# A change to a kernel

A Trainium2 kernel in raw Bass. Each change is traced through the code before it is run; then its result is given, and at the end why.

## The inputs

From the reference program:

~~~python
kernel_name = 'mk_xattn_ffn_d1_seqx_r4_ab06d1'
~~~

The reference program's inputs, by name, type and shape:

~~~text
x: float32 [4, 1024, 256]
ctx_1024: float32 [4, 64, 256]
mask_Bx1xSxS2_ik1: int32 [4, 1, 1024, 64]
L0_xattn_Wq: float32 [256, 256]
L0_xattn_bq: float32 [256]
L0_xattn_Wk: float32 [256, 16]
L0_xattn_bk: float32 [16]
L0_xattn_Wv: float32 [256, 16]
L0_xattn_bv: float32 [16]
L0_xattn_Wo: float32 [256, 256]
L0_xattn_bo: float32 [256]
L0_ffn_mix_kernel: float32 [3, 256]
L0_ffn_W1: float32 [9, 256, 64]
L0_ffn_b1: float32 [9, 64]
L0_ffn_W2: float32 [9, 64, 256]
L0_ffn_b2: float32 [9, 256]
L0_ffn_Wo1: float32 [256, 64]
L0_ffn_bo1: float32 [64]
L0_ffn_Wo2: float32 [64, 9]
L0_ffn_bo2: float32 [9]
L0_ffn_gamma: float32 [256]
L0_ffn_beta: float32 [256]
~~~

## The kernel

This version passes the check below. Parts that the changes do not touch are left out, as marked.

~~~python
from contextlib import ExitStack
import numpy as np
import concourse.bass as bass
from concourse import mybir
F32 = mybir.dt.float32
F32R = mybir.dt.float32r
BF16 = mybir.dt.bfloat16
I32 = mybir.dt.int32
ALU = mybir.AluOpType
ACT = mybir.ActivationFunctionType
AX = mybir.AxisListType
P = 128
B, S, D = 4, 1024, 256
SK = 64
H, DK = 16, 16
NPATH, DM = 9, 64
CH = 512
NJ = S // CH
NT = CH // P
KD = D // P
NQ = 4
NPAIR = H // 2
NM = 5
EPS = 1e-5
MASKED = -float(2.0 ** 100)
C_ID = 0
C_D4 = C_ID + P
C_IDK = C_D4 + 4 * SK
C_SEL = C_IDK + 4 * SK
C_E = C_SEL + NQ * 4 * SK
C_BC = C_E + NPAIR * 32
C_VM = C_BC + KD * NT * P
C_IO = C_VM + 32
C_N = C_IO + NPATH
def constants():
# ... lines 36 to 38 left out
    c[:, C_ID:C_ID + P] = np.eye(P)
    c[:, C_D4:C_D4 + 4 * SK] = (r % 64) // DK == hk // SK
    c[:, C_IDK:C_IDK + 4 * SK] = r % 64 == hk % SK
    for q in range(NQ):
# ... lines 43 to 45 left out
    for m in range(KD):
        for k in range(NT):
            at = C_BC + P * (m * NT + k)
            c[:, at:at + P] = r == 32 * k + 8 * m + np.arange(P)[None, :] // DK
    c[:, C_VM:C_VM + 32] = r // 64 == np.arange(32)[None, :] // DK
    c[:, C_IO:C_IO + NPATH] = np.arange(NPATH) - NPATH
    return c
def layer_program(nc, x, ctx, mask, Wq, bq, Wk, bk, Wv, bv, Wo, bo, mixk, W1, b1, W2, b2,
                  Wo1, bo1, Wo2, bo2, gamma, beta, consts, out):
    with ExitStack() as stack:
        def sb(name, shape, dt=F32):
            return stack.enter_context(nc.sbuf_tensor(name, shape, dt))
        def sem(name):
            return stack.enter_context(nc.semaphore(name))
# ... lines 60 to 66 left out
        wo2 = sb("wo2", [P, NPATH])
        wk = sb("wk", [P, KD, DK])
        wk8 = sb("wk8", [P, KD, P])
        wv = sb("wv", [P, KD, DK])
        bqs = sb("bqs", [P, KD])
        bks = sb("bks", [P, 1])
        bvs = sb("bvs", [P, DK])
        bos, gms, bts = sb("bos", [P, D]), sb("gms", [P, D]), sb("bts", [P, D])
        b1s = sb("b1s", [P, NM])
# ... lines 76 to 79 left out
        halfneg = sb("halfneg", [P, NT])
        khi = sb("khi", [P, B, SK], F32R)
        klo = sb("klo", [P, B, SK])
        krep = sb("krep", [P, B, SK])
        vall = sb("vall", [P, B, DK])
        kmh = sb("kmh", [P, 2, 4 * SK], F32R)
        kml = sb("kml", [P, 2, 4 * SK], F32R)
        kms = sb("kms", [P, NQ, 4 * SK], F32R)
        vd = sb("vd", [P, 2 * DK])
        def ln_buffers(n):
            return (sb(f"st{n}", [P, NT, 2, 3]), sb(f"su{n}", [P, NT, 3]), sb(f"dm{n}", [P, NT]), sb(f"mu{n}", [P, NT]),
                    sb(f"va{n}", [P, NT]), sb(f"vb{n}", [P, NT]), sb(f"ve{n}", [P, NT]), sb(f"rs{n}", [P, NT]))
# ... lines 92 to 105 left out
        ctx_in = e[0:SK, 0:2, :].rearrange("p a (b d) -> p (a b) d", d=D)
        ctxT = e[:, 2:4, :].rearrange("p c (b a s) -> p c b a s", b=B, a=2)
        rD = sb("rD", [P, P])
        osb = sb("osb", [P, KD, CH])
# ... lines 110 to 131 left out
        ps = stack.enter_context(nc.psum_tensor("ps", [P, 8, CH], F32))
# ... lines 133 to 142 left out
        s_id = sem("identity_in_bf16")
        s_setup_pe, s_setup_v = sem("setup_products"), sem("setup_copies")
        s_km = sem("score_operands_built")
        s_ln1s, s_ln1h, s_ln1p = sem("ln1_stats"), sem("ln1_halves"), sem("ln1_var_parts")
# ... lines 147 to 175 left out
        def at(b, per_row, n):
            return b * per_row + n
# ... lines 178 to 180 left out
        def halves(par):
            return (slice(0, 64), slice(64, 128)) if par == 0 else (slice(64, 128), slice(0, 64))
        def row_broadcast(vec, n, parts=P):
            return vec.rearrange("(o n) -> o n", o=1).broadcast_to([parts, n])
        NFA, NFV, NU = NM, NM + 3, 2 * NM + 3
        class Path:
            def __init__(self, filled, read_by_act, read_by_dve, hi_done, lo_done):
                self.s_f, self.s_fa, self.s_fv, self.s_hh, self.s_hl = filled, read_by_act, read_by_dve, hi_done, lo_done
            def count(self, b, j, per, n):
                raise NotImplementedError
            def filled(self, b, j, use):
                return self.count(b, j, NU, self.uses.index(use) + 1)
            def read_by_act(self, b, j, n):
                return self.count(b, j, NFA, n)
            def read_by_dve(self, b, j, n):
                return self.first + self.count(b, j, NFV, n)
# ... lines 197 to 200 left out
            def count(self, b, j, per, n):
                return at(b, NJ * per, j * per + n)
            def bank(self, j, use):
                return 6 + (j * NU + self.uses.index(use)) % 2
            def h(self, m, rows=slice(0, P)):
                return hs[rows, m, :]
            def selected(self, m, r):
                return hs[0:r, m, :] if m < 4 else h4s[0:r, :]
            def hi(self, m, r):
                return hmh[0:r, m, :]
            def lo(self, m, r):
                return hml[0:r, m, :]
            def x(self, k):
                return xh2f[:, k, :]
# ... lines 215 to 219 left out
            def count(self, b, j, per, n):
                return n
            def bank(self, j, use):
                return self.banks[use]
            def h(self, m, rows=slice(0, P)):
                return e[rows, m, :]
            def selected(self, m, r):
                return e[0:r, m, :] if m < 4 else e[0:r, 5, :]
            def hi(self, m, r):
                return qh[0:r, m, :] if m < 4 else xTh[0:r, 0, :]
            def lo(self, m, r):
                return ql[0:r, m, :] if m < 4 else xTl[0:r, 0, :]
            def x(self, k):
                return xh2[:, 1, k, :]
        usual, last = Usual(s_f, s_fa, s_fv, s_hh, s_hl), Last(s_lf, s_lfa, s_lfv, s_lhh, s_lhl)
        last_y = xin[:, 1]
        def rows_of(m):
            return P if m < 4 else DM + NPATH
        block = stack.enter_context(nc.Block())
        @block.sync
        def _(sp):
            def load(dst, src, s):
                sp.dma_start(dst, src).then_inc(s, 16)
# ... lines 243 to 246 left out
            def twice(rows):
                return rows.rearrange("p (o t) -> p o t", o=1).broadcast_to([rows.shape[0], 2, CH])
            def place_mask(b, j):
                sp.wait_ge(s_st, at(b, NJ * NPAIR, j * NPAIR))
                sp.wait_ge(s_mT, at(b, NJ, j + 1))
                for par in range(2):
                    _, mrow = halves(par)
                    sp.dma_start(qh[mrow, par::2, :].bitcast(F32), twice(mT[mrow, :])).then_inc(s_mrow, 16)
            def place_maxima(b, j):
                sp.wait_ge(s_nT, at(b, NJ, j + 1))
                for par in range(2):
                    r0 = halves(par)[1].start
                    sp.dma_start(ql[r0:r0 + 32, par::2, :].bitcast(F32), twice(nmT)).then_inc(s_nrow, 16)
            def next_inputs(b, j):
                sp.wait_ge(s_ln1, at(b, NJ, j + 1))
                sp.wait_ge(s_xb, at(b, NJ, j + 1))
                sp.dma_start(xin[:, j], xr[:, b + 1, j]).then_inc(s_x[j], 16)
                sp.wait_ge(s_mb, at(b, NJ, j + 1))
                sp.dma_start(min_[:, j], mr[:, b + 1, j]).then_inc(s_m[j], 16)
            def store(b, j):
                sp.wait_ge(s_yo, 1 + at(b, NJ, j + 1))
                sp.dma_start(outr[:, b, j], y[:, :, :]).then_inc(s_out[j], 16)
# ... lines 269 to 306 left out
            row(0, False, True)
            with sp.Fori(1, B - 1) as r:
                row(r, True, True)
            row(B - 1, True, False)
            store(B - 1, 0)
            for half in range(2):
                sp.wait_ge(s_lyo, half + 1)
                h = slice(2 * half, 2 * half + 2)
                sp.dma_start(outr[:, B - 1, 1, h], last_y[:, h, :]).then_inc(s_out[1], 16)
            for j in range(NJ):
                sp.wait_ge(s_out[j], 16 * B + (32 if j == NJ - 1 else 0))
        @block.tensor
        def _(pe):
            def two_pass(out_, lhs, rhs):
                for i in range(2):
                    for k in range(KD):
                        nc.tensor.matmul(out_, lhs[i](k), rhs(k), start=(i == 0 and k == 0), stop=False)
            def third_pass(out_, lhs, rhs):
                for k in range(KD):
                    mm = nc.tensor.matmul(out_, lhs(k), rhs(k), start=False, stop=(k == KD - 1))
                return mm
            def context_transposed():
                pe.wait_ge(s_ident, 16)
                pe.wait_ge(s_ctx, 16)
                for b in range(B):
                    for k in range(KD):
                        i = (k * B + b) * SK
                        mm = nc.tensor.transpose(ps[:, 3, i:i + SK], ctx_in[:, b, k * P:(k + 1) * P], ident[0:SK, 0:SK])
                mm.then_inc(s_setup_pe, 1)
            def keys_values():
                pe.wait_ge(s_setup_v, 2)
                pe.wait_ge(s_wk, 16 * WK_LOADS)
                for k in range(KD):
                    mm = nc.tensor.matmul(ps[:, 4, 0:B * SK].rearrange("p (b s) -> p b s", b=B), wk8[:, k, :],
                                          ctxT[:, k, :, 0, :], start=(k == 0), stop=(k == KD - 1))
                mm.then_inc(s_setup_pe, 1)
                for b in range(B):
                    for k in range(KD):
                        mm = nc.tensor.matmul(ps[:, 5, b * DK:(b + 1) * DK], ctxT[:, k, b, :, :], wv[:, k, :],
                                              start=(k == 0), stop=(k == KD - 1))
                mm.then_inc(s_setup_pe, 1)
            def t1(b, j, bank):
                pe.wait_ge(s_mb, at(b, NJ, j + 1))
                pe.wait_ge(s_mx, at(b, NJ * NT, j * NT))
                for k in range(NT):
                    mm = nc.tensor.transpose(ps_b[:, k * P:(k + 1) * P], mb[:, k, :, :], ident_b[:, :])
                mm.then_inc(s_mTp, 1)
                pe.wait_ge(s_ln1, at(b, NJ, j + 1))
                pe.wait_ge(s_nT, at(b, NJ, j))
                pe.wait_ge(s_ql, at(b, NJ, j))
                for c in range(KD):
                    if bank == 0:
                        pe.wait_ge(s_x2T, at(b, NJ * KD, (j - 2) * KD + c + 1))
                    for k in range(NT):
                        mm = nc.tensor.transpose(ps[:, bank + c, k * P:(k + 1) * P], xh1[:, k, c * P:(c + 1) * P], ident)
                    mm.then_inc(s_xTp, 1)
            def wq(b, j, bank):
                pe.wait_ge(s_xTl, at(b, NJ, j + 1))
                for m in range(KD):
                    ms = slice(m * P, (m + 1) * P)
                    two_pass(ps[:, bank + m, :], (lambda k: wqh[:, k, ms], lambda k: wql[:, k, ms]), lambda k: xTh[:, k, :])
                    third_pass(ps[:, bank + m, :], lambda k: wqh[:, k, ms], lambda k: xTl[:, k, :]).then_inc(s_qp, 1)
            def scores_for_max(b, j, k):
                if k == 0:
                    pe.wait_ge(s_qh, at(b, NJ, j + 1))
                    pe.wait_ge(s_mrow, at(b, 32 * NJ, 32 * (j + 1)))
                    pe.wait_ge(s_km, at(b, 3, 2))
                    pe.wait_ge(s_mT, at(b, NJ, j + 1))
# ... lines 375 to 379 left out
                for q in range(NQ):
                    bank = 2 + 2 * (k % 2) + q // 2
                    mm = nc.tensor.matmul(ps[:, bank, (q % 2) * 256:(q % 2 + 1) * 256],
                                          qh[:, q, k * P:(k + 1) * P], kmh[:, q % 2, :],
                                          start=True, stop=True)
                mm.then_inc(s_sn, 1)
            def negmax_transposed(b, j, bank, n):
                pe.wait_ge(s_nm, at(b, NJ, j + 1))
                if n:
                    pe.wait_ge(s_ql, at(b, NJ, j + 1))
                if bank == 0 and n:
                    pe.wait_ge(s_x1, at(b, 2 * NJ, 2 * j))
                for k in range(NT):
                    mm = nc.tensor.transpose(ps[0:32, bank, k * P:(k + 1) * P], nm[:, k, :].bitcast(F32), ident)
                mm.then_inc(s_nTp, 1)
            def scores_transposed(b, j, front):
# ... lines 396 to 400 left out
                for p in range(NPAIR):
                    q, c = p // 2, slice((p % 2) * P, (p % 2 + 1) * P)
                    bank = 2 + p % 4
                    if p >= 4 and p % 2 == 0:
                        pe.wait_ge(s_e, at(b, NJ * 4, j * 4 + p // 2 - 1))
                    nc.tensor.matmul(ps[:, bank, :], kmh[:, q % 2, c], qh[:, q, :], start=True, stop=False)
                    nc.tensor.matmul(ps[:, bank, :], kml[:, q % 2, c], qh[:, q, :], start=False, stop=False)
                    nc.tensor.matmul(ps[:, bank, :], kms[:, q, c], ql[:, q, :],
                                     start=False, stop=True).then_inc(s_st, 1)
            def pv(b, j, front, f):
# ... lines 411 to 415 left out
                for half in range(2):
                    pe.wait_ge(s_e, at(b, NJ * 4, j * 4 + 2 * half + 2))
                    for p in range(4):
                        mm = nc.tensor.matmul(ps[32 * p:32 * p + 32, half, :], vd[:, :], e[:, 4 * half + p, :],
                                              start=True, stop=True)
                mm.then_inc(s_o, 1)
                for p in range(NPAIR):
                    for k in range(NT):
                        mm = nc.tensor.matmul(ps[32 * k:32 * k + 32, 2, 0:P], cst[:, C_E + 32 * p:C_E + 32 * p + 32],
                                              e[:, p, k * P:(k + 1) * P], start=(p == 0), stop=(p == NPAIR - 1))
                mm.then_inc(s_dn, 1)
            def spread(b, j):
                pe.wait_ge(s_rd, at(b, NJ, j + 1))
                for c in range(KD):
                    for k in range(NT):
                        w = C_BC + (c * NT + k) * P
                        mm = nc.tensor.matmul(ps[:, 4 + c, k * P:(k + 1) * P], cst[:, w:w + P], rD[:, :],
                                              start=True, stop=True)
                mm.then_inc(s_bc, 1)
            def project_out(b, j, tiles):
                if tiles[0] == 0:
                    pe.wait_ge(s_osb, at(b, NJ, j + 1))
                    pe.wait_ge(s_oT, at(b, NJ, j + 1))
                for k in tiles:
                    for c in range(KD):
                        mm = nc.tensor.matmul(ps[:, k // 2, (k % 2) * D:(k % 2 + 1) * D], osb[:, c, k * P:(k + 1) * P],
                                              wo[:, c, :], start=(c == 0), stop=(c == KD - 1))
                mm.then_inc(s_wo, 1)
            def t2(b, j, front):
                if front:
                    pe.wait_ge(s_nT, at(b, NJ, j + 2))
                pe.wait_ge(s_ln2, at(b, NJ, j + 1))
                for c in range(KD):
                    for k in range(NT):
                        mm = nc.tensor.transpose(ps[:, c, k * P:(k + 1) * P], xh2[:, j, k, c * P:(c + 1) * P], ident)
                    mm.then_inc(s_x2p, 1)
            def take_slot(b, j, use, L):
# ... lines 453 to 474 left out
            def w1(b, j, m, L=usual):
                o = take_slot(b, j, f"h{m}", L)
                js, ms = slice(j * CH, (j + 1) * CH), slice(m * P, (m + 1) * P)
                pe.wait_ge(s_xmh, at(b, NJ * KD, (j + 1) * KD))
                two_pass(o, (lambda k: w1h[:, k, ms], lambda k: w1l[:, k, ms]), lambda k: xmh[:, k, js])
                pe.wait_ge(s_xml, at(b, NJ * KD, (j + 1) * KD))
                third_pass(o, lambda k: w1h[:, k, ms], lambda k: xml[:, k, js]).then_inc(L.s_f, 1)
            def gate(b, j, L=usual):
                o = take_slot(b, j, "gate", L)
                pe.wait_ge(L.s_fa, L.read_by_act(b, j, 1))
                for k in range(NT):
                    mm = nc.tensor.matmul(o[:, k * NPATH:(k + 1) * NPATH], thT[DM:, k * P:(k + 1) * P],
                                          wo2[DM:, :], start=True, stop=True)
                mm.then_inc(L.s_f, 1)
            def rep(b, j, m, L=usual):
# ... lines 490 to 492 left out
                for k in range(NT):
                    ks = slice(k * P, (k + 1) * P)
                    for a in range(2):
                        p = 2 * m + a
                        if p < NPATH:
                            sel = oh[:, k, p:p + 1].broadcast_to([P, DM])
                            mm = nc.tensor.matmul(o[a * DM:(a + 1) * DM, ks], sel, ident_b[:, :], start=True, stop=True)
                        else:
                            mm = nc.tensor.matmul(o[DM:DM + NPATH, ks], oh[:, k, 0:NPATH], ident_b[:, :],
                                                  start=True, stop=True)
                mm.then_inc(L.s_f, 1)
            def w2_product(b, j, i, L=usual):
                o = take_slot(b, j, ("w2a", "w2b")[i], L)
                for k in (2 * i, 2 * i + 1):
                    ks, n = slice(k * P, (k + 1) * P), 0
                    for h, w in ((L.hi, w2h), (L.hi, w2l), (L.lo, w2h)):
                        for m in range(NM):
# ... lines 510 to 514 left out
                            n += 1
                            mm = nc.tensor.matmul(o[:, (k % 2) * D:(k % 2 + 1) * D], h(m, r)[:, ks], w[0:r, m, :],
                                                  start=(n == 1), stop=(n == 3 * NM))
                mm.then_inc(L.s_f, 1)
            def step(n, front, f, after):
                fb = 0 if f else 6
                if n:
                    scores_transposed(*n, front)
                if front:
                    wq(*front, fb)
                if f:
                    w1(*f, 4)
                    w1(*f, 0)
                    w1(*f, 1)
                    gate(*f)
                if n:
                    pv(*n, front, f)
                if f:
                    w1(*f, 2)
                    w1(*f, 3)
                    rep(*f, 0)
                elif front:
                    scores_for_max(*front, 0)
                if n:
                    spread(*n)
                if f:
                    rep(*f, 1)
                if f and front:
                    scores_for_max(*front, 0)
                if f:
                    rep(*f, 2)
                if front:
                    scores_for_max(*front, 1)
                if f:
                    rep(*f, 3)
                if front:
                    scores_for_max(*front, 2)
                if n:
                    project_out(*n, (0, 1))
                if f:
                    rep(*f, 4)
                if front:
                    scores_for_max(*front, 3)
                if n:
                    project_out(*n, (2, 3))
                if f:
                    w2_product(*f, 0)
                if front:
                    negmax_transposed(*front, fb if n else 0, n)
                if f:
                    w2_product(*f, 1)
                if after and not f:
                    t1(*after, 6)
                if n:
                    t2(*n, front)
                if after and f:
                    t1(*after, 0)
            context_transposed()
            keys_values()
            pe.wait_ge(s_id, 1)
            t1(0, 0, 6)
            pe.wait_ge(s_wqh, 1)
            pe.wait_ge(s_wql, 1)
            step(None, (0, 0), None, (0, 1))
            pe.wait_ge(s_cst, 16)
            pe.wait_ge(s_wo_in, 32)
            step((0, 0), (0, 1), None, (1, 0))
            step((0, 1), (1, 0), None, (1, 1))
            for done in (s_w1h, s_w1l, s_w2h, s_w2l):
                pe.wait_ge(done, 1)
            with pe.Fori(1, B - 1) as r:
                step((r, 0), (r, 1), (r - 1, 0), (r + 1, 0))
                step((r, 1), (r + 1, 0), (r - 1, 1), (r + 1, 1))
            step((B - 1, 0), (B - 1, 1), (B - 2, 0), None)
            step((B - 1, 1), None, (B - 2, 1), None)
            f0, f1 = (B - 1, 0), (B - 1, 1)
            w1(*f0, 4)
            w1(*f0, 0)
            w1(*f0, 1)
            gate(*f0)
            w1(*f0, 2)
            w1(*f0, 3)
            rep(*f0, 0)
            rep(*f0, 1)
            w1(*f1, 4, last)
            rep(*f0, 2)
            w1(*f1, 0, last)
            rep(*f0, 3)
            w1(*f1, 1, last)
            rep(*f0, 4)
            gate(*f1, last)
# ... lines 606 to 614 left out
        def _(act):
            def load(dst, src, s):
                act.dma_start(dst, src).then_inc(s, 16)
            load(ctx_in, ctx.rearrange("b s d -> s b d"), s_ctx)
            load(wk[:, :, :], Wk.rearrange("(c p) n -> p c n", p=P), s_wk)
            load(wv[:, :, :], Wv.rearrange("(c p) n -> p c n", p=P), s_wk)
            load(bks[:, :], bk.rearrange("(h p o) -> h p o", h=1, o=1).broadcast_to([P // DK, DK, 1]), s_wk)
            load(bvs[:, :], row_broadcast(bv, DK), s_wk)
            load(wq32, Wq.rearrange("(c p) n -> p c n", p=P), s_wq)
            load(bqs[:, :], bq.rearrange("(c p) -> p c", p=P), s_wq)
            def wq_high():
                act.wait_ge(s_wq, 32)
                nc.scalar.activation(wqh[:, :, :], wq32, ACT.Copy).then_inc(s_wqh, 1)
            def split_ffn_weights():
                act.wait_ge(s_wf, 16 * WF_LOADS)
                nc.scalar.activation(w1h[:, :, :], w1_32, ACT.Copy).then_inc(s_w1h, 1)
                nc.scalar.activation(w2h[:, 0:4, :], w2_32[:, 0:4, :], ACT.Copy)
                r = DM + NPATH
                nc.scalar.activation(w2h[0:r, 4, :], w2_32[0:r, 4, :], ACT.Copy).then_inc(s_w2h, 1)
            def copies_t1(b, j, bank):
                act.wait_ge(s_mTp, at(b, NJ, j + 1))
                act.wait_ge(s_mrow, at(b, 32 * NJ, 32 * j))
                nc.scalar.activation(mT[:, :], ps_b, ACT.Copy).then_inc(s_mT, 1)
                act.wait_ge(s_qp, at(b, NJ * KD, j * KD))
                for c in range(KD):
                    act.wait_ge(s_xTp, at(b, NJ * KD, j * KD + c + 1))
                    nc.scalar.activation(xTh[:, c, :], ps[:, bank + c, :], ACT.Copy).then_inc(s_xTh, 1)
            def q_hi(b, j, bank):
                act.wait_ge(s_st, at(b, NJ * NPAIR, j * NPAIR))
                for m in range(KD):
                    act.wait_ge(s_qp, at(b, NJ * KD, j * KD + m + 1))
                    for par in range(2):
                        r, _ = halves(par)
                        a = nc.scalar.activation(qh[r, 2 * m + par, :], ps[r, bank + m, :], ACT.Identity, bias=bqs[r, m:m + 1])
                a.then_inc(s_qh, 1)
            def maxima(b, j, bank):
                act.wait_ge(s_nTp, at(b, NJ, j + 1))
                act.wait_ge(s_nrow, at(b, 32 * NJ, 32 * j))
                nc.scalar.activation(nmT, ps[0:32, bank, :], ACT.Copy).then_inc(s_nT, 1)
            def softmax_exp(b, j):
                act.wait_ge(s_dn, at(b, NJ, j))
                for i in range(4):
                    act.wait_ge(s_st, at(b, NJ * NPAIR, j * NPAIR + 2 * i + 2))
                    bank = 2 + 2 * (i % 2)
                    nc.scalar.activation(e[:, 2 * i:2 * i + 2, :], ps[:, bank:bank + 2, :], ACT.Exp).then_inc(s_e, 1)
            def pv_copy(b, j):
                act.wait_ge(s_o, at(b, NJ, j + 1))
                act.wait_ge(s_wo, at(b, 2 * NJ, 2 * j))
                nc.scalar.activation(osb[:, :, :], ps[:, 0:2, :], ACT.Copy).then_inc(s_osb, 1)
            def copy_t2(b, j):
                act.wait_ge(s_xm, at(b, NJ * KD, 0))
                for c in range(KD):
                    act.wait_ge(s_x2p, at(b, NJ * KD, j * KD + c + 1))
                    nc.scalar.activation(x2T[:, c, 1 + j * CH:1 + (j + 1) * CH], ps[:, c, :], ACT.Copy).then_inc(s_x2T, 1)
            def layernorm1_apply(b, j):
                act.wait_ge(s_xTp, at(b, NJ * KD, j * KD))
                act.wait_ge(s_ln1b, at(b, NJ, j + 1))
                for k in range(NT):
                    a = nc.scalar.activation(xh1[:, k, :], xin[:, j, k, :], ACT.Identity,
                                             bias=ln1[5][:, k:k + 1], scale=ln1[7][:, k:k + 1])
                a.then_inc(s_ln1, 1)
            def mixed_hi(b, j, first=0):
                for c in range(KD):
                    act.wait_ge(s_xm, at(b, NJ * KD, j * KD + c + 1))
                    nc.scalar.activation(xmh[:, c, j * CH + first:(j + 1) * CH], xm[:, c, first:], ACT.Copy).then_inc(s_xmh, 1)
            def early_mixed_hi():
                for c in range(KD):
                    act.wait_ge(s_early, c + 1)
                    nc.scalar.activation(xmh[:, c, 0:CH - 1], xm[:, c, 0:CH - 1], ACT.Copy).then_inc(s_earlyh, 1)
# ... lines 684 to 696 left out
            def keep_xh2(b, j):
                act.wait_ge(s_yg, 1 + at(b, NJ, j))
                nc.scalar.activation(xh2f[:, :, :], xh2[:, j], ACT.Copy).then_inc(s_xh2f, 1)
            def selected_hi(b, j, m, L=usual):
                act.wait_ge(L.s_fv, L.read_by_dve(b, j, m + 2))
                r = rows_of(m)
                nc.scalar.activation(L.hi(m, r), L.selected(m, r), ACT.Copy).then_inc(L.s_hh, 1)
            def step(n, front, f, after):
                if n:
                    softmax_exp(*n)
                if f and f[1] == 0 and n:
                    mixed_hi(*f)
                if front:
                    q_hi(*front, 0 if f else 6)
                if f:
                    hidden(*f, 4)
                    hidden(*f, 0)
                if n and not front:
                    early_mixed_hi()
                if f:
                    hidden(*f, 1)
                if f and f[1] == 0 and n:
                    mixed_hi(f[0], 1)
                if n:
                    pv_copy(*n)
                if f:
                    hidden(*f, 2)
                    hidden(*f, 3)
                    keep_xh2(*f)
                if after:
                    layernorm1_apply(*after)
                if f:
                    for m in range(NM):
                        selected_hi(*f, m)
                if n and n[1] == 0 and not f:
                    split_ffn_weights()
                if front:
                    maxima(*front, 0 if f or not n else 6)
                if after and not f:
                    copies_t1(*after, 6)
                if n:
                    copy_t2(*n)
                if n and not front:
                    mixed_hi(n[0], 0, CH - 1)
                if after and f:
                    copies_t1(*after, 0)
# ... lines 743 to 763 left out
            keep_xh2(*f0)
            selected_hi(*f0, 0)
            hidden(*f1, 4, last)
            selected_hi(*f0, 1)
            hidden(*f1, 0, last)
            selected_hi(*f0, 2)
            hidden(*f1, 1, last)
            selected_hi(*f0, 3)
            selected_hi(*f0, 4)
            hidden(*f1, 2, last)
            hidden(*f1, 3, last)
            for m in range(NM):
                selected_hi(*f1, m, last)
        @block.vector
        def _(dve):
            v = nc.vector
            def memsets():
                v.memset(x2T[:, :, 0:1], 0.0).then_inc(s_fv, 1)
                v.memset(x2T[:, :, S + 1:S + 2], 0.0)
                v.memset(oh[:, :, :], 0.0)
            def transposed_context_copied():
                dve.wait_ge(s_setup_pe, 1)
                for a in range(2):
                    ins = v.tensor_copy(ctxT[:, :, :, a, :], ps[:, 3, :].rearrange("p (c b s) -> p c b s", c=KD, b=B))
                ins.then_inc(s_setup_v, 1)
            def key_weights_repeated():
                dve.wait_ge(s_wk, 16 * WK_LOADS)
                v.tensor_copy(wk8[:, :, :].rearrange("p c (h d) -> p c h d", h=8),
                              wk[:, :, :].rearrange("p c (h d) -> p c h d", h=1).broadcast_to([P, KD, 8, DK])).then_inc(s_setup_v, 1)
            def keys_values():
                dve.wait_ge(s_setup_pe, 2)
                v.tensor_scalar(krep[:, :, :], ps[:, 4, 0:B * SK].rearrange("p (b s) -> p b s", b=B), bks[:, 0:1],
                                float(DK) ** -0.5, ALU.add, ALU.mult).then_inc(s_setup_v, 1)
                dve.wait_ge(s_setup_v, 3)
                v.tensor_copy(khi[:, :, :], krep[:, :, :]).then_inc(s_setup_v, 1)
                dve.wait_ge(s_setup_pe, 3)
                dve.wait_ge(s_setup_v, 4)
                v.tensor_tensor(klo[:, :, :], krep[:, :, :], khi[:, :, :].bitcast(F32), ALU.subtract)
                v.tensor_tensor(vall[:, :, :], ps[:, 5, 0:B * DK].rearrange("p (b d) -> p b d", b=B),
                                bvs[:, :].rearrange("p (b d) -> p b d", b=1).broadcast_to([P, B, DK]),
                                ALU.add).then_inc(s_setup_v, 1)
            def constant_rows():
                dve.wait_ge(s_rows, 16)
                for q in range(NQ):
                    _, m = halves(q % 2)
                    v.tensor_copy(kms[m, q, :], cst[m, C_SEL + q * 256:C_SEL + (q + 1) * 256])
                for par in range(2):
                    _, m = halves(par)
                    a = v.tensor_copy(kmh[m, par, :], cst[m, C_IDK:C_IDK + 256])
                a.then_inc(s_kc, 1)
            def wq_lo():
                dve.wait_ge(s_wqh, 1)
                v.tensor_tensor(wql[:, :, :], wq32, wqh[:, :, :].bitcast(F32), ALU.subtract).then_inc(s_wql, 1)
            def ffn_weights_lo():
                dve.wait_ge(s_w1h, 1)
                v.tensor_tensor(w1l[:, :, :], w1_32, w1h[:, :, :].bitcast(F32), ALU.subtract).then_inc(s_w1l, 1)
                dve.wait_ge(s_w2h, 1)
                v.tensor_tensor(w2l[:, 0:4, :], w2_32[:, 0:4, :], w2h[:, 0:4, :].bitcast(F32), ALU.subtract)
                r = DM + NPATH
                v.tensor_tensor(w2l[0:r, 4, :], w2_32[0:r, 4, :], w2h[0:r, 4, :].bitcast(F32),
                                ALU.subtract).then_inc(s_w2l, 1)
                dve.wait_ge(s_w2l, 1)
                v.memset(hs[DM:, 4, :], 1.0).then_inc(s_ones, 1)
            def last_finish(b, j):
                c = at(b, NJ, j + 1)
                dve.wait_ge(s_ln3v, c)
                for k in range(NT):
                    a = v.scalar_tensor_tensor(out=last_y[:, k, :], in0=last.x(k), scalar=ln3[3][:, k:k + 1], in1=gms[:, :],
                                               op0=ALU.subtract, op1=ALU.mult)
                a.then_inc(s_lyg, 1)
                dve.wait_ge(s_lyg, 1)
# ... lines 835 to 841 left out
            def row_stats(src, ln, tiles):
                for k in tiles:
                    a = v.bn_stats(ln[0][:, k].rearrange("p a c -> p (a c)"), src(k))
                return a
            def variance(ln, sems, count, stats_count, sign=1.0):
# ... lines 847 to 849 left out
                v.tensor_tensor(su[:, :, :], st[:, :, 0, :], st[:, :, 1, :], ALU.add)
                v.tensor_tensor(dm[:, :], st[:, :, 0, 1], st[:, :, 1, 1], ALU.subtract).then_inc(s_halves, 1)
                dve.wait_ge(s_halves, count)
                v.tensor_scalar(mu[:, :], su[:, :, 1], 0.5 * sign, None, ALU.mult)
# ... lines 854 to 858 left out
            def stats(src, ln, sems, count, sign=1.0):
                row_stats(src, ln, range(NT)).then_inc(sems[0], 1)
                variance(ln, sems, count, count, sign)
            def normalise(dst, src, ln, s_r, s_done, count):
                dve.wait_ge(s_r, count)
                for k in range(NT):
                    a = v.tensor_scalar(dst(k), src(k), ln[3][:, k:k + 1], ln[7][:, k:k + 1], ALU.subtract, ALU.mult)
                a.then_inc(s_done, 1)
            def layernorm1_stats(b, j):
                c = at(b, NJ, j + 1)
                dve.wait_ge(s_x[j], at(b, 16, 16))
                stats(lambda k: xin[:, j, k, :], ln1, (s_ln1s, s_ln1h, s_ln1p, s_ln1v), c, -1.0)
                dve.wait_ge(s_m[j], at(b, 16, 16))
                dve.wait_ge(s_mTp, at(b, NJ, j))
                v.tensor_scalar(mb[:, :, :, :], min_[:, j].rearrange("p k (a s) -> p k a s", a=1).broadcast_to([P, NT, 2, SK]),
                                0, MASKED, ALU.is_equal, ALU.mult).then_inc(s_mb, 1)
            def x_lo(b, j, bank):
                dve.wait_ge(s_qp, at(b, NJ * KD, j * KD))
                for c in range(KD):
                    dve.wait_ge(s_xTh, at(b, NJ * KD, j * KD + c + 1))
                    a = v.tensor_tensor(xTl[:, c, :], ps[:, bank + c, :], xTh[:, c, :].bitcast(F32), ALU.subtract)
                a.then_inc(s_xTl, 1)
            def q_lo(b, j, bank):
                dve.wait_ge(s_qh, at(b, NJ, j + 1))
                for m in range(KD):
                    for par in range(2):
                        r, _ = halves(par)
                        a = v.scalar_tensor_tensor(out=ql[r, 2 * m + par, :], in0=ps[r, bank + m, :], scalar=bqs[r, m:m + 1],
                                                   in1=qh[r, 2 * m + par, :].bitcast(F32), op0=ALU.add, op1=ALU.subtract)
                a.then_inc(s_ql, 1)
            def take_max(b, j, k):
                dve.wait_ge(s_sn, at(b, NJ * NT, j * NT + k + 1))
                bank = 2 + 2 * (k % 2)
                v.tensor_reduce(mx[:, k, :].rearrange("p (a h) -> p a h", a=2),
                                ps[:, bank:bank + 2, :].rearrange("p a (h s) -> p a h s", s=SK),
                                AX.X, ALU.max).then_inc(s_mx, 1)
            def negate_max(b, j):
                dve.wait_ge(s_mx, at(b, NJ * NT, (j + 1) * NT))
                v.tensor_scalar(nm[:, :, 0:H], mx[:, :, :], -1.0, None, ALU.mult).then_inc(s_nmh, 1)
                dve.wait_ge(s_nmh, at(b, NJ, j + 1))
                v.scalar_tensor_tensor(out=nm[:, :, H:2 * H], in0=mx[:, :, :], scalar=-1.0,
                                       in1=nm[:, :, 0:H].bitcast(F32), op0=ALU.mult, op1=ALU.subtract).then_inc(s_nm, 1)
            def invert(b, j):
                dve.wait_ge(s_dn, at(b, NJ, j + 1))
                v.reciprocal(rD[:, :], ps[:, 2, 0:P]).then_inc(s_rd, 1)
            def attn_normalise(b, j):
                dve.wait_ge(s_bc, at(b, NJ, j + 1))
                dve.wait_ge(s_osb, at(b, NJ, j + 1))
                v.tensor_tensor(osb[:, :, :], osb[:, :, :], ps[:, 4:6, :], ALU.mult).then_inc(s_oT, 1)
            def x1_stats(b, j, half):
                c = at(b, NJ, j + 1)
                h = slice(2 * half, 2 * half + 2)
                dve.wait_ge(s_xb, c)
                dve.wait_ge(s_wo, at(b, 2 * NJ, 2 * j + half + 1))
                v.tensor_tensor(x1[:, j, h, :], ps[:, half, :].rearrange("p (k d) -> p k d", d=D), x1[:, j, h, :],
                                ALU.add).then_inc(s_x1, 1)
                dve.wait_ge(s_x1, at(b, 2 * NJ, 2 * j + half + 1))
                row_stats(lambda k: x1[:, j, k, :], ln2, (2 * half, 2 * half + 1)).then_inc(s_ln2s, 1)
                if half:
                    variance(ln2, (s_ln2s, s_ln2h, s_ln2p, s_ln2v), c, 2 * c)
            def layernorm2_apply(b, j, f):
                c = at(b, NJ, j + 1)
                if f:
                    dve.wait_ge(s_xh2f, at(f[0], NJ, f[1] + 1))
                normalise(lambda k: xh2[:, j, k, :], lambda k: x1[:, j, k, :], ln2, s_ln2r, s_ln2, c)
# ... lines 924 to 941 left out
            def early_mix(b):
                mix(b, 0, 0, CH - 1, (s_early1, s_early2, s_early))
                for c in range(KD):
                    dve.wait_ge(s_earlyh, c + 1)
                    v.tensor_tensor(xml[:, c, 0:CH - 1], xm[:, c, 0:CH - 1], xmh[:, c, 0:CH - 1].bitcast(F32), ALU.subtract)
            def mixed_lo(b, j, first=0):
                for c in range(KD):
                    dve.wait_ge(s_xmh, at(b, NJ * KD, j * KD + c + 1))
                    js = slice(j * CH + first, (j + 1) * CH)
                    v.tensor_tensor(xml[:, c, js], xm[:, c, first:], xmh[:, c, js].bitcast(F32), ALU.subtract).then_inc(s_xml, 1)
            def argmax(b, j, L=usual):
                bank = L.bank(j, "gate")
# ... lines 954 to 962 left out
                def per_tile(t):
                    return t[:, :].rearrange("p (k n) -> p k n", n=1).broadcast_to([P, NT, NPATH])
# ... lines 965 to 971 left out
            def select(b, j, m, L=usual):
                dve.wait_ge(L.s_fa, L.read_by_act(b, j, min(m + 2, NFA)))
                dve.wait_ge(L.s_f, L.filled(b, j, f"rep{m}"))
                r = rows_of(m)
                v.tensor_tensor(L.selected(m, r), L.h(m, slice(0, r)), ps[0:r, L.bank(j, f"rep{m}"), :],
                                ALU.mult).then_inc(L.s_fv, 1)
            def selected_lo(b, j, m, L=usual):
                dve.wait_ge(L.s_hh, L.count(b, j, NM, m + 1))
                r = rows_of(m)
                v.tensor_tensor(L.lo(m, r), L.selected(m, r), L.hi(m, r).bitcast(F32), ALU.subtract).then_inc(L.s_hl, 1)
            def residual_stats(b, j, half, L=usual):
                c = at(b, NJ, j + 1)
# ... lines 984 to 994 left out
            def layernorm3_apply(b, j):
                c = at(b, NJ, j + 1)
                normalise(lambda k: xh2f[:, k, :], lambda k: xh2f[:, k, :], ln3, s_ln3r, s_ln3, c)
# ... lines 998 to 1038 left out
                    q_lo(*front, 6)
                if n:
                    x1_stats(*n, 1)
                    layernorm2_apply(*n, f)
                if f:
                    residual_stats(*f, 0)
                if n and not front:
                    mix(n[0], 0, CH - 1)
                    mixed_lo(n[0], 0, CH - 1)
                if f:
                    residual_stats(*f, 1)
                if n and not front:
                    mix(n[0], 1)
                    mixed_lo(n[0], 1)
                if after:
                    x_lo(*after, 0 if f else 6)
                if f:
                    layernorm3_apply(*f)
                if n and n[1] == NJ - 1 and front:
                    if not f:
                        dve.wait_ge(s_wf, 16 * WF_LOADS)
                    mix(n[0], 0)
                    mixed_lo(n[0], 0)
            transposed_context_copied()
            layernorm1_stats(0, 0)
            dve.wait_ge(s_ident, 16)
            v.tensor_copy(ident_b[:, :], ident).then_inc(s_id, 1)
            memsets()
            key_weights_repeated()
            keys_values()
            constant_rows()
            wq_lo()
            x_lo(0, 0, 6)
            step(None, (0, 0), None, (0, 1))
            step((0, 0), (0, 1), None, (1, 0))
            ffn_weights_lo()
            step((0, 1), (1, 0), None, (1, 1))
            with dve.Fori(1, B - 1) as r:
                step((r, 0), (r, 1), (r - 1, 0), (r + 1, 0))
                step((r, 1), (r + 1, 0), (r - 1, 1), (r + 1, 1))
            step((B - 1, 0), (B - 1, 1), (B - 2, 0), None)
            step((B - 1, 1), None, (B - 2, 1), None)
            f0, f1 = (B - 1, 0), (B - 1, 1)
            v.memset(e[DM:, 4, :], 1.0).then_inc(s_lones, 1)
            dve.wait_ge(s_lones, 1)
            argmax(*f0)
            select(*f0, 0)
            select(*f0, 1)
            selected_lo(*f0, 0)
            select(*f0, 2)
            selected_lo(*f0, 1)
            select(*f0, 3)
            selected_lo(*f0, 2)
            select(*f0, 4)
            selected_lo(*f0, 3)
            selected_lo(*f0, 4)
            argmax(*f1, last)
            select(*f1, 0, last)
            select(*f1, 1, last)
            residual_stats(*f0, 0)
            selected_lo(*f1, 0, last)
            select(*f1, 2, last)
            selected_lo(*f1, 1, last)
# ... lines 1102 to 1110 left out
            last_finish(B - 1, 1)
        @block.gpsimd
        def _(pool):
            g = nc.gpsimd
            g.memset(halfneg[:, :], -0.5).then_inc(s_init, 1)
            g.memset(kml[:, :, :].bitcast(F32), 0.0)
            g.memset(ql[:, :, :].bitcast(F32), 0.0).then_inc(s_init, 1)
            g.memset(unused[:, 0:1], 0.0).then_inc(s_yg, 1)
            g.memset(unused[:, 1:2], 0.0).then_inc(s_yo, 1)
            g.memset(unused[:, 2:3], 0.0).then_inc(s_out[1], 16)
            g.memset(unused[:, 3:4], 0.0).then_inc(s_hl, 1)
            def operands(b):
                pool.wait_ge(s_st, at(b, NJ * NPAIR, 0))
                def keys(src, rows):
                    k = src[rows, bass.ds(b, 1), :]
                    return k.broadcast_to([64, 4, SK])
                def d4(rows):
                    return cst[rows, C_D4:C_D4 + 256].rearrange("p (h s) -> p h s", h=4)
                def to(dst, rows, i):
                    return dst[rows, i, :].rearrange("p (h s) -> p h s", h=4)
                for par in range(2):
                    r, _ = halves(par)
                    g.tensor_tensor(to(kmh, r, par), keys(khi[:, :, :].bitcast(F32), r), d4(r), ALU.mult)
                    g.tensor_tensor(to(kml, r, par), keys(klo, r), d4(r), ALU.mult)
                    for q in (par, par + 2):
                        a = g.tensor_tensor(to(kms, r, q), keys(khi[:, :, :].bitcast(F32), r), d4(r), ALU.mult)
                    a.then_inc(s_km, 1)
                    pool.wait_ge(s_km, at(b, 3, par + 1))
            def value_operand(b):
                pool.wait_ge(s_cst, 16)
                pool.wait_ge(s_dn, at(b, NJ, 0))
                g.tensor_tensor(vd[:, :].rearrange("p (h d) -> p h d", h=2), vall[:, bass.ds(b, 1), :].broadcast_to([P, 2, DK]),
                                cst[:, C_VM:C_VM + 32].rearrange("p (h d) -> p h d", h=2), ALU.mult).then_inc(s_km, 1)
            def rstd(ln, s_v, s_r, c):
                pool.wait_ge(s_v, c)
                g.tensor_tensor(ln[7][:, :], ln[6][:, :], halfneg[:, :], ALU.pow).then_inc(s_r, 1)
            def rstd1(b, j):
                c = at(b, NJ, j + 1)
                rstd(ln1, s_ln1v, s_ln1r, c)
                pool.wait_ge(s_ln1r, c)
                g.tensor_tensor(ln1[5][:, :], ln1[3][:, :], ln1[7][:, :], ALU.mult).then_inc(s_ln1b, 1)
            def add_bo(b, j, f):
                if f:
                    pool.wait_ge(s_x1b, at(f[0], NJ, f[1] + 1))
                pool.wait_ge(s_x[j], at(b, 16, 16))
                g.tensor_tensor(x1[:, j], xin[:, j], bos[:, :].rearrange("p (k d) -> p k d", k=1).broadcast_to([P, NT, D]),
                                ALU.add).then_inc(s_xb, 1)
            def add_beta(b, j):
                pool.wait_ge(s_yo, 1 + at(b, NJ, j))
                g.tensor_tensor(x1b[:, :, :], x1[:, j], bts[:, :].rearrange("p (k d) -> p k d", k=1).broadcast_to([P, NT, D]),
                                ALU.add).then_inc(s_x1b, 1)
            def mixed_lo(b, j):
                for c in range(KD):
                    pool.wait_ge(s_xmh, at(b, NJ * KD, j * KD + c + 1))
                    js = slice(j * CH, (j + 1) * CH)
                    g.tensor_tensor(xml[:, c, js], xm[:, c, :], xmh[:, c, js].bitcast(F32), ALU.subtract).then_inc(s_xml, 1)
            def finish(b, j):
                c = at(b, NJ, j + 1)
                pool.wait_ge(s_ln3, c)
                if j == 0:
                    pool.wait_ge(s_out[1], at(b, 16, 16))
                else:
                    pool.wait_ge(s_out[0], at(b, 16, 16))
                g.tensor_tensor(y[:, :, :], xh2f[:, :, :], gms[:, :].rearrange("p (k d) -> p k d", k=1).broadcast_to([P, NT, D]),
                                ALU.mult).then_inc(s_yg, 1)
                pool.wait_ge(s_yg, 1 + c)
                pool.wait_ge(s_x1b, c)
                g.tensor_tensor(y[:, :, :], y[:, :, :], x1b[:, :, :], ALU.add).then_inc(s_yo, 1)
            def selected_lo(b, j, m):
                pool.wait_ge(s_hh, usual.count(b, j, NM, m + 1))
                r = rows_of(m)
                g.tensor_tensor(usual.lo(m, r), usual.selected(m, r), usual.hi(m, r).bitcast(F32), ALU.subtract).then_inc(s_hl, 1)
            def step(n, front, f, after):
                if f:
                    add_beta(*f)
                if n:
                    add_bo(*n, f)
                if front and front[1] == 0:
                    operands(front[0])
                if f and f[1] == 0 and n:
                    mixed_lo(f[0], 1)
                if after:
                    rstd1(*after)
                if front and front[1] == 0:
                    value_operand(front[0])
                if f and n:
                    for m in range(NM):
                        selected_lo(*f, m)
                if n:
                    rstd(ln2, s_ln2v, s_ln2r, at(n[0], NJ, n[1] + 1))
                if f:
                    rstd(ln3, s_ln3v, s_ln3r, at(f[0], NJ, f[1] + 1))
                if f:
                    finish(*f)
            pool.wait_ge(s_init, 2)
            rstd1(0, 0)
            pool.wait_ge(s_setup_v, 5)
            pool.wait_ge(s_kc, 1)
            step(None, (0, 0), None, (0, 1))
            pool.wait_ge(s_wo_in, 32)
            step((0, 0), (0, 1), None, (1, 0))
            pool.wait_ge(s_wf, 16 * WF_LOADS)
            step((0, 1), (1, 0), None, (1, 1))
            with pool.Fori(1, B - 1) as r:
                step((r, 0), (r, 1), (r - 1, 0), (r + 1, 0))
                step((r, 1), (r + 1, 0), (r - 1, 1), (r + 1, 1))
# ... lines 1217 to 1225 left out
WK_LOADS = 4
WF_LOADS = KD + 1 + 4 + 3 + 4
_PREFIX = ("L0_xattn_", "L0_ffn_")
_ATTN = ["Wq", "bq", "Wk", "bk", "Wv", "bv", "Wo", "bo"]
_FFN = ["mix_kernel", "W1", "b1", "W2", "b2", "Wo1", "bo1", "Wo2", "bo2", "gamma", "beta"]
def kernel(**inputs):
# ... lines 1232 to 1237 left out
    args = [nc.dram_tensor(f"in_{n}", a.shape, mybir.dt.from_np(a.dtype), kind="ExternalInput").ap()
            for n, a in arrays.items()]
    out = nc.dram_tensor("out_0", (B, S, D), F32, kind="ExternalOutput").ap()
# ... lines 1241 to 1244 left out
~~~

## The check

Each version is built for the chip and then run in the instruction-level simulator with its race detector on. The run must end, and the outputs must be finite and agree with the reference within bounds. A version can fail by a data race, a semaphore race, a deadlock, NaN or inf, wrong values, a read of memory that it has not written, or a refusal by the build. The simulator fills memory that was never written with NaN and refuses most reads of bytes that still belong to an earlier tile.

## Change 1, to the kernel above

~~~diff
--- before.py
+++ after.py
@@ -333,13 +333,14 @@
                         i = (k * B + b) * SK
                         mm = nc.tensor.transpose(ps[:, 3, i:i + SK], ctx_in[:, b, k * P:(k + 1) * P], ident[0:SK, 0:SK])
                 mm.then_inc(s_setup_pe, 1)
-            def keys_values():
+            def keys():
                 pe.wait_ge(s_setup_v, 2)
                 pe.wait_ge(s_wk, 16 * WK_LOADS)
                 for k in range(KD):
                     mm = nc.tensor.matmul(ps[:, 4, 0:B * SK].rearrange("p (b s) -> p b s", b=B), wk8[:, k, :],
                                           ctxT[:, k, :, 0, :], start=(k == 0), stop=(k == KD - 1))
                 mm.then_inc(s_setup_pe, 1)
+            def values():
                 for b in range(B):
                     for k in range(KD):
                         mm = nc.tensor.matmul(ps[:, 5, b * DK:(b + 1) * DK], ctxT[:, k, b, :, :], wv[:, k, :],
@@ -570,9 +571,10 @@
                 if after and f:
                     t1(*after, 0)
             context_transposed()
-            keys_values()
+            keys()
             pe.wait_ge(s_id, 1)
             t1(0, 0, 6)
+            values()
             pe.wait_ge(s_wqh, 1)
             pe.wait_ge(s_wql, 1)
             step(None, (0, 0), None, (0, 1))
@@ -790,15 +792,16 @@
                 dve.wait_ge(s_wk, 16 * WK_LOADS)
                 v.tensor_copy(wk8[:, :, :].rearrange("p c (h d) -> p c h d", h=8),
                               wk[:, :, :].rearrange("p c (h d) -> p c h d", h=1).broadcast_to([P, KD, 8, DK])).then_inc(s_setup_v, 1)
-            def keys_values():
+            def keys():
                 dve.wait_ge(s_setup_pe, 2)
                 v.tensor_scalar(krep[:, :, :], ps[:, 4, 0:B * SK].rearrange("p (b s) -> p b s", b=B), bks[:, 0:1],
                                 float(DK) ** -0.5, ALU.add, ALU.mult).then_inc(s_setup_v, 1)
                 dve.wait_ge(s_setup_v, 3)
                 v.tensor_copy(khi[:, :, :], krep[:, :, :]).then_inc(s_setup_v, 1)
+                dve.wait_ge(s_setup_v, 4)
+                v.tensor_tensor(klo[:, :, :], krep[:, :, :], khi[:, :, :].bitcast(F32), ALU.subtract).then_inc(s_setup_v, 1)
+            def values():
                 dve.wait_ge(s_setup_pe, 3)
-                dve.wait_ge(s_setup_v, 4)
-                v.tensor_tensor(klo[:, :, :], krep[:, :, :], khi[:, :, :].bitcast(F32), ALU.subtract)
                 v.tensor_tensor(vall[:, :, :], ps[:, 5, 0:B * DK].rearrange("p (b d) -> p b d", b=B),
                                 bvs[:, :].rearrange("p (b d) -> p b d", b=1).broadcast_to([P, B, DK]),
                                 ALU.add).then_inc(s_setup_v, 1)
@@ -1065,10 +1068,11 @@
             v.tensor_copy(ident_b[:, :], ident).then_inc(s_id, 1)
             memsets()
             key_weights_repeated()
-            keys_values()
+            keys()
             constant_rows()
             wq_lo()
             x_lo(0, 0, 6)
+            values()
             step(None, (0, 0), None, (0, 1))
             step((0, 0), (0, 1), None, (1, 0))
             ffn_weights_lo()
@@ -1137,6 +1141,7 @@
                     a.then_inc(s_km, 1)
                     pool.wait_ge(s_km, at(b, 3, par + 1))
             def value_operand(b):
+                pool.wait_ge(s_setup_v, 6)
                 pool.wait_ge(s_cst, 16)
                 pool.wait_ge(s_dn, at(b, NJ, 0))
                 g.tensor_tensor(vd[:, :].rearrange("p (h d) -> p h d", h=2), vall[:, bass.ds(b, 1), :].broadcast_to([P, 2, DK]),
~~~

### Trace

1. Hunks in order.
 - PE `keys_values` is split: `keys()` writes bank 4 and `values()` writes bank 5, each with one `s_setup_pe` increment.
 - PE prologue: `keys()`, `s_id` wait, `t1(0, 0, 6)`, then `values()`.
 - DVE `keys_values` is split: `keys()` makes krep, khi and klo, and klo gains its own `s_setup_v` increment. `values()` makes vall from bank 5.
 - DVE prologue: `values()` moves behind `constant_rows`, `wq_lo` and `x_lo(0, 0, 6)`.
 - Pool `value_operand` gains `pool.wait_ge(s_setup_v, 6)`. The earlier Pool wait `pool.wait_ge(s_setup_v, 5)` is untouched.

2. Counts on `s_setup_v`. Context copy gives 1, wk8 gives 2, krep 3, khi 4, klo 5, vall 6. The old sequence had klo without an increment and vall as 5. So the old value 5 meant "bank 5 has been read"; the new value 5 means only "klo is written". `s_setup_pe` still gives 1 (transposes), 2 (keys), 3 (values), and the DVE waits are 1, 2 and 3 in that order.

3. Do the key operands still arrive in time? Pool's `operands(0)` reads khi and klo after `s_setup_v` 5, which is klo's own completion and follows khi's 4. DVE's `dve.wait_ge(s_setup_v, 4)` still stands between khi's write and klo's read. The constant rows of kmh and kms are covered by `pool.wait_ge(s_kc, 1)`. These reads close.

4. Does Pool read vall early? vall is read only in `value_operand`, which now begins with a wait for 6. In the first trip 6 is vall's completion; for b = 1, 2, 3 the count stays at 6 and the wait passes. The order on Pool is `operands(0)`, `rstd1(0, 1)`, `value_operand(0)`; nothing in DVE `values()` needs Pool to have gone past that point, so the new wait makes no cycle here.

5. Can the PE and DVE prologues deadlock? PE `t1(0, 0, 6)` needs `s_mb` 1, `s_ln1` 1 and `s_id`. `s_mb` and `s_id` come from DVE lines ahead of `keys()`; `s_ln1` comes from ACT, after DVE's statistics and Pool's `rstd1(0, 0)`, which precedes Pool's wait for 5. PE `keys()` needs `s_setup_v` 2, from `key_weights_repeated`. DVE `x_lo` needs `s_xTh` 1 and 2, from ACT after `t1`. DVE `values()` needs `s_setup_pe` 3, which PE issues right after `t1` without another wait. No cycle.

6. Are the operands of the moved PE products intact? ctxT is `e[:, 2:4, :]`. Its next writer is ACT `softmax_exp(0, 0)`, which waits for `s_st` 2, from PE products in the next step, behind `values()` in PE order; the Trainium skill's TensorE page says matmuls start and complete in program order. wv was covered by PE's wait on `s_wk` in `keys()`. Both operands are intact.

7. Does `t1` share bank 5? It writes banks 6 and 7 and `ps_b`, whose definition is left out. In the passing version `t1(0, 0, 6)` waited for `s_mb` 1, which DVE issues before it reads banks 4 and 5. A `ps_b` in either bank would have had no order against the krep and vall reads there. Its bank is therefore not 5 as far as the passing run shows, and no conflict with ACT's `mT` copy is claimed.

8. Who writes bank 5 after `values()`? In `step(None, (0, 0), None, (0, 1))`, n and f are None, so fb = 6. `wq` writes banks 6 and 7. `scores_for_max(0, 0, 0)` gives bank 2 + q // 2, banks 2 and 3. `scores_for_max(0, 0, 1)` gives 2 + 2 + q // 2, banks 4 and 5. So bank 5 columns 0 to 511 are overwritten at k = 1, including columns 0 to 63 that DVE reads for vall.

9. What orders DVE's vall read before that write? The printed waits at k = 0 are `s_qh` 1, `s_mrow` 32, `s_km` 2 and `s_mT` 1.
 - `s_qh`: ACT `q_hi` waits for `s_st` 0 and `s_qp` 1 and 2; PE `wq` waits for `s_xTl` 1. `x_lo` raises `s_xTl` before `values()` on DVE, so it proves nothing about vall.
 - `s_mrow`: SP's `place_mask` waits for `s_st` 0 and `s_mT` 1, from ACT's copy after `t1`. That does not include vall.
 - `s_km` 2: Pool's two `operands(0)` increments, behind `s_setup_v` 5 and `s_kc` 1. Before the change, 5 was vall itself, and this was the chain that protected bank 5. After it, 5 is klo and `s_kc` comes from `constant_rows`, both before `values()`.
 - The new wait for 6 sits in `value_operand`, whose increment is the third on `s_km`; PE asks here only for 2.

10. Could another line close it? Lines 375 to 379 of `scores_for_max` and SP's `row` are left out and are not guessed at. Among printed DVE lines, `take_max(0, 0, 0)` follows `values()` in program order, but it frees banks 2 and 3; the alternating expression `2 + 2 * (k % 2)` gives k = 1 the other pair. Attention readers of banks 4 and 5 have not run for (0, 0). No printed chain carries vall's completion to PE by k = 1.

11. What happens at that pair? PE `values()` raises `s_setup_pe` to 3 and goes on to `wq`. DVE may issue vall at any time after `x_lo`. PE's k = 1 product may overwrite bank 5 while vall is unread. In usual timing vall probably finishes earlier, since twelve `wq` products lie between, but timing is not an order. The Trainium skill's PSUM page says the bank does not arbitrate and that engines must be separated by semaphores per bank and quadrant; PE writing and DVE reading on all quadrants of bank 5 is such a pair.

12. Remaining places. ident_b, wk8 and wql keep their former waits. The operations of the split are the old ones with the same operands, so no new engine rule arises. Their values are unchanged if the order holds.

13. Forecast: the finding is the unordered pair on bank 5, DVE's vall read in `values()` against PE's `scores_for_max(0, 0, 1)`. It appears in the first step and is exposed by the changed meaning of `s_setup_v` 5. A race detector should report it even if the values come out right. The reservation is the five left-out lines in `scores_for_max`.

Verdict before the run: it fails with a data race (chance of passing: 17 in 100).

### Result

The version failed with a data race.

~~~text
PsumBankConflict: PSUM bank conflict (core 0): PE WRITE(ps) and the earlier DVE READ(ps) both use PSUM bank 5, partitions 0-31, and nothing orders them: the earlier instruction is DVE instruction #31 and engine PE is only synchronized with DVE instructions through #30.
Prior Instruction I-3006 : DVE TensorTensor wait:S[setup_products]>=3 out=[dt.float32@vall_set:[[64, 128], [1, 64]]] in=[dt.float32@ps_set+2560:[[4096, 128], [1, 64]], dt.float32@bvs_set:[[16, 128], [0, 4], [1, 16]]] op=AluOpType.add  update:S[setup_copies]++1
Current Instruction I-279 :  PE Matmult out=[dt.float32@ps_set+2560:[[4096, 128], [1, 256]]] in=[dt.float32r@kmh_set:[[512, 128], [1, 256]], dt.float32r@qh_set+1152:[[2048, 128], [1, 128]]] start_tensor_calc=True stop_tensor_calc=True tile_size=(128, 128) tile_position=(0, 0) 
~~~

## Trying a fix

Steps 8 to 10 found this fault. DVE #31 is the `vall` add in `values()`; the PE product reads `qh_set+1152` (q = 2, k = 1) and writes bank 5. PE knows DVE only through #30. The repair must make PE wait for `s_setup_v` 6, once, before the first step.

~~~diff
--- before.py
+++ after.py
@@ -578,4 +578,5 @@
             pe.wait_ge(s_wqh, 1)
             pe.wait_ge(s_wql, 1)
+            pe.wait_ge(s_setup_v, 6)
             step(None, (0, 0), None, (0, 1))
             pe.wait_ge(s_cst, 16)
~~~

Count 6 is the completion of the `vall` add, so every later PE write to bank 5 follows that read. The wait cannot close a cycle: DVE reaches the add through `x_lo`, fed by ACT after `t1`, and needs `s_setup_pe` 3, all raised before PE waits. No later increment disturbs the count. Pool keeps its own wait for 6. The remaining risk is a second fault in left-out lines that the stopped run hid. Chance of passing: 93 in 100.

The patched version passed the check.

The run confirms that the wait orders the pair; it was not run on a chip. The patch cures the fault and keeps the split. It gives up a little: `wq` and the k = 0 scores now also wait for vall, though only bank 5 needs it. "must make PE wait" "before the first step" is too strong: ahead of the k = 1 products would do. "all raised before PE waits" is false of `s_xTh`; only `t1`, which feeds it, stands before the wait.

## Why change 1 failed

Two engines that touch one bank and quadrant need an order, as the Trainium skill's PSUM page states. Before the change two more printed chains gave it besides step 9's: vall stood ahead of `wq_lo()`, whose `s_wql` 1 PE waits for before the first step, and ahead of `x_lo(0, 0, 6)`, whose `s_xTl` 1 `wq(0, 0, 6)` waits for. The move of `values()` broke both. On a chip an overlap would raise an error and corrupt reads, and a late read would find scores.

The trace in hindsight. Step 9 decided it: it tests each printed wait of `scores_for_max` at k = 0. Step 8 gives the right bank, and the message's operands confirm it.

Step 6 is false in a number: the next writer of ctxT "waits for `s_st` 2". ctxT is `e[:, 2:4, :]`, written at i = 1 of `softmax_exp`, which waits for 0 + 2 × 1 + 2 = 4. The conclusion of the step stands. Step 9 also calls the `s_km` chain "the chain that protected bank 5" before the change. It was not the only one, since `s_wql` and `s_xTl` were then raised behind vall; step 13 likewise names only the changed meaning of 5 and not the move behind `wq_lo` and `x_lo`.

The failing result settles step 10's doubt: the left-out lines of `scores_for_max` do not order vall's read. Step 7 rested on the left-out definition of `ps_b` and inferred its place from the passing run. The patched version passed with that part of the change untouched.

To carry over. When an increment is added ahead of another on a shared semaphore, list every wait on the old value and what it protected through later semaphores, PSUM bank reuse included. When an instruction is moved, list also the increments that used to come behind it on its engine. A new wait that guards only the data's reader does not restore the bank's protection.
